# A change to a kernel

A Trainium2 kernel in raw Bass. Each change is traced through the code before it is run; then its result is given, and at the end why.

## The inputs

From the reference program:

~~~python
kernel_name = 'mk_cond_resid_d4_seqx_r8_7f0c8b'
~~~

The reference program's inputs, by name, type and shape:

~~~text
x: float32 [32, 32, 256]
itok_B_0_7: int32 [32]
itok_Bx257_0_4111: int32 [32, 257]
itok_B_37_3939: int32 [32]
itok_B_1_198: int32 [32]
itok_B_0_6: int32 [32]
L0_cond_weights: float32 [8, 32, 32]
L1_cond_Wq: float32 [256, 256]
L1_cond_Wk: float32 [128, 256]
L1_cond_Wv: float32 [128, 256]
L1_cond_Wo: float32 [256, 256]
L1_cond_q_norm_scale: float32 [32]
L1_cond_k_norm_scale: float32 [32]
L1_cond_k_blocks: float32 [4112, 4, 16, 32]
L1_cond_v_blocks: float32 [4112, 4, 16, 32]
L2_cond_weights: float32 [200, 32, 32]
L3_cond_W: float32 [256, 256]
L3_cond_A: float32 [8, 16, 256]
L3_cond_Bm: float32 [8, 256, 16]
L3_cond_scalings: float32 [8]
~~~

## The kernel

This version passes the check below.

~~~python
import concourse.bass as bass
from concourse import mybir
from contextlib import ExitStack
F32 = mybir.dt.float32
I32 = mybir.dt.int32
U32 = mybir.dt.uint32
ALU = mybir.AluOpType
ACT = mybir.ActivationFunctionType
AX_X = mybir.AxisListType.X
P = 128
B, T, D = 32, 32, 256
G, HPG, HD = 4, 2, 32
H = G * HPG
BLOCK, NBLK, NPHYS = 16, 257, 4112
WINDOW = 128
SCALE = 256.0 ** -0.5
EPS = 1e-6
NT = B * T // P
BPT = P // T
NS = WINDOW // BLOCK + 3
NW = 3
SP_ = NS * BLOCK
CH = (96, 80)
NU = NW * B
GB = 8
NG = B // GB
PG = 12 * GB
NR = NS * GB
NO = (NS - NW) * GB
KVW = 2 * G * HD
BIG = 1e30
PI = 3.1415925
TWO_PI = (6.28125, 0.0019350051879882812, 3.019916050561733e-07)
MAGIC = 12582912.0
_C = [("ident", 128), ("ones", 128), ("u1", NU), ("j0", NU), ("invf", 16), ("s8", NG + 1), ("b257", NG + 1), ("own", NG), ("t", 1),
      ("j1", NT), ("aid", 1), ("halfpi", 1)]
C_AT, NC_ = {}, 0
for _n, _w in _C:
    C_AT[_n] = (NC_, _w)
    NC_ += _w
_I = [("kvtok", NT), ("kvrow", NG + 1), ("kvb", B), ("subj", NT), ("cond", NT), ("adapt", B), ("row", NT)]
I_AT, NI_ = {}, 0
for _n, _w in _I:
    I_AT[_n] = (NI_, _w)
    NI_ += _w
NPOS = NT + NG + 1 + B
NMASK = WINDOW // BLOCK + 1
NA = BLOCK - 1 + T
HT = NT // 2
MR = 12
PR = 3
def program(nc, x, ints, consts, fdata, table, masks, kv, w0, w2, wqkv, wo, w3, ball, out):
    kv_new = nc.dram_tensor("kv_new", (NU, BLOCK * KVW), F32, kind="Internal").ap()
    v_win = nc.dram_tensor("v_win", (NG, NS, BLOCK, GB, P), F32, kind="Internal").ap()
    x_rows = x.rearrange("(i p) f -> p i f", p=P)
    out_rows = out.rearrange("(i p) f -> p i f", p=P)
    ctx = ExitStack()
    with ctx:
        def sb(name, shape, dt=F32):
            return ctx.enter_context(nc.sbuf_tensor(name, shape, dt))
        def pb(name, shape, dt=F32):
            return ctx.enter_context(nc.psum_tensor(name, shape, dt))
        def sem(name):
            return ctx.enter_context(nc.semaphore(name))
        cst = sb("cst", [P, NC_])
        ii = sb("ii", [P, NI_], I32)
        fd = sb("fd", [P, 65])
        xs = sb("xs", [P, NT, D])
        wqkv_sb = sb("wqkv_sb", [P, 2, 512])
        wo_sb = sb("wo_sb", [P, HPG, D])
        w3_sb = sb("w3_sb", [P, 2, 384])
        ball_sb = sb("ball_sb", [P, D])
        win = sb("win", [PG, NG, BLOCK * KVW])
        KT = sb("KT", [P, 2, GB, NS, BLOCK])
        qT = sb("qT", [P, B, HPG, T])
        mask = sb("mask", [P, MR, SP_])
        w0bd = sb("w0bd", [P, NT, P])
        w2bd = sb("w2bd", [P, NT, P])
        x0T = sb("x0T", [P, NT, 2, P])
        q = sb("q", [P, NT, H * HD])
        kvn = sb("kvn", [P, NT, KVW])
        sq = sb("sq", [P, HT, H * HD])
        yn = sb("yn", [P, HT, H * HD])
        tc_ = sb("tc_", [P, HT, H * HD])
        ts_ = sb("ts_", [P, HT, H * HD])
        st = sb("st", [P, 8, HT * H])
        cosT = sb("cosT", [P, NT, 16])
        sinT = sb("sinT", [P, NT, 16])
        sc1 = sb("sc1", [P, 4, 16])
        CC = sb("CC", [P, NT, 4, 16])
        SS = sb("SS", [P, NT, 4, 16])
        m3 = sb("m3", [P, B])
        ia = sb("ia", [P, 2, NPOS], I32)
        fa = sb("fa", [P, 2, NPOS])
        i0 = sb("i0", [P, NT], I32)
        i2 = sb("i2", [P, NT], I32)
        it = sb("it", [P, NG + 1], I32)
        fr = sb("fr", [P, 4, NG + 1])
        tb = sb("tb", [PG, NG + 1], I32)
        tbf = sb("tbf", [PG, NG + 1])
        tbk = sb("tbk", [PG, NG], I32)
        rep = sb("rep", [NU, 2, NU])
        wr = sb("wr", [P, 2, NU])
        wt = sb("wt", [P, 2, NW, NT])
        iov = sb("iov", [PG, NG], I32)
        isc = sb("isc", [P, NT], I32)
        im = sb("im", [P, B], I32)
        imf = sb("imf", [P, B])
        tk = sb("tk", [P, 8, NT])
        tw = sb("tw", [P, 2, 2, NT])
        tj = sb("tj", [P, NU])
        mx = sb("mx", [P, B, 2])
        nmx = sb("nmx", [P, B, 2])
        ssum = sb("ssum", [P, B, 2])
        rs = sb("rs", [P, B, 2])
        V = sb("V", [CH[0], 2, 2, GB, P])
        own = V[:, :, :, :, :].rearrange("p a c b f -> p (a c b f)")
        scratch = KT[:, :, :, :, :].rearrange("p a b s o -> p (a b s o)")
        m_a, m_b, m_c = (scratch[:, k * NT * NU:(k + 1) * NT * NU].rearrange("p (i u) -> p i u", u=NU)
                         for k in range(3))
        sm = sb("sm", [P, 2, 2, SP_])
        pr = sb("pr", [P, PR, 2, SP_])
        PT = sb("PT", [CH[0], 2, 2, 2, P])
        oT = sb("oT", [P, 2, HPG, P])
        x1 = sb("x1", [P, 2, D])
        x2T = sb("x2T", [P, 2, 2, P])
        xaT = sb("xaT", [P, 2, P])
        res = sb("res", [P, 2, D])
        def C(name):
            a, w = C_AT[name]
            return cst[:, a:a + w]
        def I(name):
            a, w = I_AT[name]
            return ii[:, a:a + w]
        ident = C("ident")
        ps = [pb(f"ps{i}", [P, 512]) for i in range(8)]
        PS_S, PS_P, PS_W, PS_Q, PS_O, PS_X, PS_Y = (0, 1), 2, 3, 4, 5, 6, 7
        names = ("ints consts fdata wqkv wo w3 ball tab pre it rep repp im tbz i0 i2 own tbk row cand pch trig sin rope idx "
                 "w0bd w2bd w3i x0p x0s kvp kve qp qe xtp xte sqs ss rt inv rot qtp qte wp we wev vst "
                 "scp smx nm ex rc pn ptp pte ob oe x1p x1e x2p x2e xap xae yp ye dch").split()
        S = {n: sem("s_" + n) for n in names}
        win_sem = [sem(f"s_win_{i}") for i in range(NG)]
        w0_sem = [sem(f"s_w0_{i}") for i in range(NT)]
        w2_sem = [sem(f"s_w2_{i}") for i in range(NT)]
        ov_sem = [sem(f"s_ov_{i}") for i in range(NG)]
        v_sem = [sem(f"s_v_{i}") for i in range(NG)]
        x_sem = [sem(f"s_x_{i}") for i in range(2)]
        tabown = sem("s_tabown")
        mask_sem = [sem(f"s_mask_{i}") for i in range(MR)]
        sc_sem = sem("s_sc")
        out_sem = [sem(f"s_out_{i}") for i in range(2)]
        block = ctx.enter_context(nc.Block())
        LAG_P, LAG_O = 2, 3
        def tail_tile(n, stage):
            m = n - LAG_O - stage
            return m // BPT if m >= 0 and m % BPT == BPT - 1 and m < B else None
        STEPS = B + LAG_O + 6
        WF = BLOCK // 4
        def window_fill_at(n):
            first = 1 if n < GB else GB - WF
            f = (n // GB + 1) * WF + n % GB - first
            return f if first <= n % GB < first + WF and n < B and f < NG * WF else None
        def window_bank(f):
            return (PS_W, PS_Q, PS_X, PS_Y)[f] if f < WF else PS_W
        X_FIRST = 4
        X_AT = {0: (4,), 2: (5, 6, 7)}
        Q_AT = {6: 4, 7: 5, 8: 6, 9: 7}
        def u_row(a, n=NT, m=NU):
            return a.unsqueeze(1).broadcast_to([P, n, m])
        def u_col(a, n=NT, m=NU):
            return a.unsqueeze(2).broadcast_to([P, n, m])
        off_b = fa[:, 1, NT + NG + 1:NPOS]
        def part(n):
            return (G if n < 2 else H), n % 2
        def rope_operands(n):
            nh, half = part(n)
            w, a = nh * HD, 2 if n < 2 else 0
            tiles = slice(HT * half, HT * half + HT)
            def heads(t):
                return t.rearrange("p i (h d) -> p i h d", d=HD)
            def table(t):
                return t[:, tiles, a:a + 2, :].rearrange("p i a d -> p i (a d)").unsqueeze(2)\
                    .broadcast_to([P, HT, nh, HD])
            return (heads((kvn if n < 2 else q)[:, tiles, 0:w]), heads(yn[:, :, 0:w]), heads(tc_[:, :, 0:w]),
                    heads(ts_[:, :, 0:w]), table(CC), table(SS),
                    st[:, 7, 0:nh * HT].rearrange("p (i h) -> p i h", h=nh).unsqueeze(3).broadcast_to([P, HT, nh, HD]))
        @block.sync
        def _(sp):
            sp.dma_start(ii[:, :], ints).then_inc(S["ints"], 16)
            sp.dma_start(cst[:, :], consts).then_inc(S["consts"], 16)
            for half in range(2):
                tiles = slice(HT * half, HT * half + HT)
                sp.dma_start(xs[:, tiles, :], x_rows[:, tiles, :]).then_inc(x_sem[half], 16)
            sp.wait_ge(S["own"], 16)
            sp.dma_start(kv_new, own).then_inc(S["pre"], 16)
            for g in range(NG):
                sp.wait_ge(ov_sem[g], 16)
                rows = win[:, g, :].rearrange("p (o c) -> p o c", c=KVW)[:, :, P:KVW]
                for s in range(NS):
                    sp.dma_start(v_win[g, s].rearrange("o b f -> b o f"), rows[GB * s:GB * s + GB])\
                        .then_inc(S["vst"], 16)
                sp.wait_ge(S["vst"], 16 * NS * (g + 1))
                if g >= 2:
                    sp.wait_ge(S["ob"], GB * (g - 1))
                v_rows = v_win[g].rearrange("s o b f -> (s o) (b f)")
                for c in range(2):
                    sp.dma_start(V[0:CH[c], g % 2, c, :, :].rearrange("p b f -> p (b f)"),
                                 v_rows[c * CH[0]:c * CH[0] + CH[c], :]).then_inc(v_sem[g], 16)
        @block.gpsimd
        def _(pool):
            def gather(dst, src, idx, s, **kw):
                pool.indirect_dma_start(out=dst, out_offset=None, in_=src,
                                        in_offset=bass.IndirectOffsetOnAxis(ap=idx, axis=0), **kw).then_inc(s, 16)
            def load_mask(b):
                if b >= MR:
                    pool.wait_ge(S["smx"], 2 * (b - MR + 1))
                gather(mask[:, b % MR, :], masks, im[:, b:b + 1], mask_sem[b % MR])
            def load_mix(wbd, w, idx, i, sems):
                gather(wbd[:, i, :], w, idx[:, i:i + 1], sems[i])
            def load_table(g):
                gather(tb[:, g:g + 1], table, it[0:PG, g:g + 1], tabown if g == NG else S["tab"],
                       bounds_check=B * NBLK - 1, oob_is_err=False)
            def load_window(g):
                gather(win[:, g, :], kv, tbk[:, g:g + 1], win_sem[g], bounds_check=NPHYS - 1, oob_is_err=False)
            placed = [0]
            def order(ins):
                placed[0] += 1
                ins.then_inc(S["pch"], 1)
                pool.wait_ge(S["pch"], placed[0])
            nc.gpsimd.memset(tb[:, :], 2 * NPHYS).then_inc(S["tbz"], 1)
            pool.wait_ge(S["i0"], 1)
            for i in range(2):
                load_mix(w0bd, w0, i0, i, w0_sem)
            pool.wait_ge(S["it"], 1)
            pool.wait_ge(S["tbz"], 1)
            load_table(NG)
            for i in range(2, 4):
                load_mix(w0bd, w0, i0, i, w0_sem)
            for g in range(NG):
                load_table(g)
            pool.wait_ge(tabown, 16)
            gather(own, kv, tb[:, NG:NG + 1], S["own"], bounds_check=NPHYS - 1, oob_is_err=False)
            for i in range(4, NT):
                load_mix(w0bd, w0, i0, i, w0_sem)
            pool.wait_ge(S["row"], 3)
            order(nc.gpsimd.tensor_tensor(tj[:, :].rearrange("p (k b) -> p k b", k=NW),
                                 C("j0").rearrange("p (k b) -> p k b", k=NW),
                                 off_b.unsqueeze(1).broadcast_to([P, NW, B]), ALU.subtract))
            order(nc.gpsimd.tensor_tensor(m_b[:, :, :], u_row(tj[:, :]), u_col(tk[:, 4, :]), ALU.add))
            nc.gpsimd.tensor_tensor(m_b[:, :, 0:B], m_b[:, :, 0:B], m_c[:, :, 0:B], ALU.mult)\
                .then_inc(S["cand"], 1)
            nc.gpsimd.tensor_tensor(m_b[:, :, 2 * B:NU], m_b[:, :, 2 * B:NU], m_c[:, :, 2 * B:NU], ALU.mult)\
                .then_inc(S["cand"], 1)
            pool.wait_ge(S["im"], 1)
            for b in range(2):
                load_mask(b)
            pool.wait_ge(S["tbk"], 1)
            load_window(0)
            for b in range(2, 4):
                load_mask(b)
            load_window(1)
            for b in range(4, 6):
                load_mask(b)
            pool.wait_ge(S["idx"], 1)
            pool.wait_ge(S["pre"], 16)
            for i in range(NT):
                pool.wait_ge(S["kve"], i + 1)
                pool.wait_ge(S["rot"], i // HT + 1)
                pool.indirect_dma_start(
                    out=kv_new.rearrange("u (o c) -> (u o) c", o=BLOCK),
                    out_offset=bass.IndirectOffsetOnAxis(ap=isc[:, i:i + 1], axis=0),
                    in_=kvn[:, i, :], in_offset=None,
                    bounds_check=NU * BLOCK - 1, oob_is_err=False).then_inc(sc_sem, 16)
            pool.wait_ge(sc_sem, 16 * NT)
            def residual_2(i):
                pool.wait_ge(w2_sem[i], 16)
                nc.gpsimd.tensor_tensor(w2bd[:, i, :], w2bd[:, i, :], ident, ALU.add).then_inc(S["w2bd"], 1)
            def overlay(g):
                pool.wait_ge(win_sem[g], 16)
                gather(win[:, g, :], kv_new, iov[:, g:g + 1], ov_sem[g], bounds_check=NU - 1, oob_is_err=False)
            overlay(0)
            overlay(1)
            raw, y, tc, tsn, cc, ss, inv = rope_operands(3)
            combine = nc.gpsimd.tensor_tensor
            pool.wait_ge(S["qe"], NT)
            pool.wait_ge(S["rot"], 3)
            combine(tc, raw, cc, ALU.mult)
            order(combine(tsn, raw, ss, ALU.mult))
            combine(y[:, :, :, 0:16], tc[:, :, :, 0:16], tsn[:, :, :, 16:32], ALU.subtract)
            order(combine(y[:, :, :, 16:32], tc[:, :, :, 16:32], tsn[:, :, :, 0:16], ALU.add))
            for b in range(6, 8):
                load_mask(b)
            pool.wait_ge(S["inv"], 4)
            combine(raw, y, inv, ALU.mult).then_inc(S["rot"], 1)
            for b in range(8, MR):
                load_mask(b)
            for i in range(4):
                load_mix(w2bd, w2, i2, i, w2_sem)
            pool.wait_ge(v_sem[0], 32)
            load_window(2)
            load_window(3)
            for i in range(4):
                residual_2(i)
            load_mix(w2bd, w2, i2, 4, w2_sem)
            load_mix(w2bd, w2, i2, 5, w2_sem)
            overlay(2)
            for b in range(MR, MR + 4):
                load_mask(b)
            overlay(3)
            load_mix(w2bd, w2, i2, 6, w2_sem)
            load_mix(w2bd, w2, i2, 7, w2_sem)
            for b in range(MR + 4, MR + 6):
                load_mask(b)
            for i in range(4, NT):
                residual_2(i)
            for b in range(MR + 6, B):
                load_mask(b)
        def acopy(dst, src):
            return nc.scalar.activation(dst, src, ACT.Copy)
        def window_out(f, copy):
            g, o = f // WF, 4 * (f % WF)
            engine = nc.scalar if copy is acopy else nc.vector
            engine.wait_ge(S["wp"], f + 1)
            copy(KT[:, g % 2, :, :, o:o + 4].rearrange("p b s o -> p o s b"),
                 ps[window_bank(f)][:, 0:4 * NR].rearrange("p (o s b) -> p o s b", o=4, b=GB))\
                .then_inc(S["we" if copy is acopy else "wev"], 1)
        @block.scalar
        def _(act):
            act.dma_start(wqkv_sb[:, :, :], wqkv).then_inc(S["wqkv"], 16)
            act.dma_start(fd[:, :], fdata).then_inc(S["fdata"], 16)
            act.wait_ge(S["trig"], 1)
            nc.scalar.activation(sinT[:, :, :], sinT[:, :, :], ACT.Sin).then_inc(S["sin"], 1)
            nc.scalar.activation(cosT[:, :, :], cosT[:, :, :], ACT.Sin, bias=C("halfpi"), scale=-1.0)\
                .then_inc(S["sin"], 1)
            act.dma_start(wo_sb[:, :, :], wo).then_inc(S["wo"], 16)
            act.dma_start(w3_sb[:, :, :], w3).then_inc(S["w3"], 16)
            act.dma_start(ball_sb[:, :], ball).then_inc(S["ball"], 16)
            def x0T_out(i):
                act.wait_ge(S["x0p"], i + 1)
                acopy(x0T[:, i, :, :].rearrange("p a b -> p (a b)"), ps[i % 2][:, 0:256]).then_inc(S["x0s"], 1)
            def squares(n):
                nh, half = part(n)
                tiles = slice(HT * half, HT * half + HT)
                if n >= 1:
                    act.wait_ge(S["ss"], n)
                src = kvn if n < 2 else q
                act.wait_ge(S["kve" if n < 2 else "qe"], HT * (half + 1))
                nc.scalar.activation(sq[:, :, 0:nh * HD], src[:, tiles, 0:nh * HD], ACT.Square).then_inc(S["sqs"], 1)
            def root(n):
                nh, _half = part(n)
                act.wait_ge(S["ss"], n + 1)
                nc.scalar.activation(st[:, 1, 0:nh * HT], st[:, 0, 0:nh * HT], ACT.Sqrt).then_inc(S["rt"], 1)
            def q_raw(i):
                act.wait_ge(S["qp"], i + 1)
                acopy(q[:, i, :], ps[4 + i % 2][:, 0:256]).then_inc(S["qe"], 1)
            def x0_out(i):
                act.wait_ge(S["xtp"], i + 1)
                acopy(xs[:, i, :], ps[6 + i % 2][:, 0:256]).then_inc(S["xte"], 1)
            x0T_out(0)
            for i in range(NT):
                if i == HT:
                    x0T_out(i)
                if i + 1 not in (HT, NT):
                    x0T_out(i + 1)
                act.wait_ge(S["kvp"], i + 1)
                acopy(kvn[:, i, :], ps[2 + i % 2][:, 0:KVW]).then_inc(S["kve"], 1)
                if i == HT - 1:
                    squares(0)
                    root(0)
            squares(1)
            for i in range(HT):
                q_raw(i)
            root(1)
            squares(2)
            for i in range(HT, NT):
                q_raw(i)
            root(2)
            squares(3)
            for i in range(X_FIRST):
                x0_out(i)
            for f in (0, 1):
                window_out(f, acopy)
            root(3)
            for n in range(STEPS):
                if (i := tail_tile(n, 5)) is not None:
                    act.wait_ge(S["yp"], i + 1)
                    if i >= 2:
                        act.wait_ge(out_sem[i % 2], 16 * (i // 2))
                    acopy(res[:, i % 2, :], ps[PS_Y][:, 0:256]).then_inc(S["ye"], 1)
                    act.wait_ge(S["ye"], i + 1)
                    act.dma_start(out_rows[:, i, :], res[:, i % 2, :]).then_inc(out_sem[i % 2], 16)
                m = n - LAG_P
                if 0 <= m < B:
                    act.wait_ge(S["ptp"], m + 1)
                    if m >= 2:
                        act.wait_ge(S["ob"], m - 1)
                    for c in range(2):
                        last = acopy(PT[0:CH[c], m % 2, c, :, :].rearrange("p b c -> p (b c)"),
                                     ps[PS_P][0:CH[c], 256 * c:256 * c + 256])
                    last.then_inc(S["pte"], 1)
                for i in X_AT.get(n, ()):
                    x0_out(i)
                if (f := window_fill_at(n)) is not None:
                    window_out(f, acopy)
                if n < B:
                    act.wait_ge(S["nm"], n + 1)
                    if n >= PR:
                        act.wait_ge(S["ptp"], n - PR + 1)
                    for p in range(2):
                        nc.scalar.activation(pr[:, n % PR, p, :], sm[:, n % 2, p, :], ACT.Exp,
                                             bias=nmx[:, n, p:p + 1], scale=SCALE,
                                             accum_out=ssum[:, n, p:p + 1]).then_inc(S["ex"], 1)
            for j in range(2):
                act.wait_ge(out_sem[j], 16 * NT // 2)
        @block.vector
        def _(dve):
            chain = [0]
            def link(ins):
                chain[0] += 1
                ins.then_inc(S["dch"], 1)
                dve.wait_ge(S["dch"], chain[0])
            v = nc.vector
            dve.wait_ge(S["ints"], 16)
            v.scalar_tensor_tensor(out=i0[:, :], in0=I("subj"), scalar=float(P), in1=I("row"), op0=ALU.mult,
                                   op1=ALU.add).then_inc(S["i0"], 1)
            v.scalar_tensor_tensor(out=i2[:, :], in0=I("cond"), scalar=float(P), in1=I("row"), op0=ALU.mult,
                                   op1=ALU.add).then_inc(S["i2"], 1)
            v.tensor_scalar(ia[:, 0, :], ii[:, 0:NPOS], 4, None, ALU.arith_shift_right)
            link(v.tensor_scalar(ia[:, 1, :], ii[:, 0:NPOS], 15, None, ALU.bitwise_and))
            link(v.tensor_copy(fa[:, :, :], ia[:, :, :]))
            slot_row = fa[:, 0, NT:NT + NG + 1]
            slot_b = fa[:, 0, NT + NG + 1:NPOS]
            off_tok = fa[:, 1, 0:NT]
            dve.wait_ge(S["consts"], 16)
            link(v.tensor_tensor(fr[:, 0, :], slot_row, C("s8"), ALU.add))
            link(v.tensor_scalar(fr[:, 0, :], fr[:, 0, :], 0.0, float(NBLK - 1), ALU.max, ALU.min))
            v.tensor_tensor(it[:, :], fr[:, 0, :], C("b257"), ALU.add).then_inc(S["it"], 1)
            ang, red = cosT, SS[:, :, 0, :]
            link(v.tensor_scalar(tk[:, 0, :], I("kvtok"), C("t"), None, ALU.add))
            link(v.tensor_tensor(ang[:, :, :], tk[:, 0, :].unsqueeze(2).broadcast_to([P, NT, 16]),
                                 C("invf").unsqueeze(1).broadcast_to([P, NT, 16]), ALU.mult))
            turns = CC[:, :, 0, :]
            link(v.tensor_scalar(turns, ang[:, :, :], 1.0 / 6.283185307179586, MAGIC, ALU.mult, ALU.add))
            link(v.tensor_scalar(turns, turns, MAGIC, None, ALU.subtract))
            src = ang[:, :, :]
            for piece in TWO_PI:
                link(v.scalar_tensor_tensor(out=red, in0=turns, scalar=-piece, in1=src,
                                            op0=ALU.mult, op1=ALU.add))
                src = red
            link(v.tensor_scalar(red, red, PI, -PI, ALU.min, ALU.max))
            v.tensor_copy(sinT[:, :, :], red)
            v.scalar_tensor_tensor(out=cosT[:, :, :], in0=red, scalar=-1.0, in1=red,
                                   op0=ALU.mult, op1=ALU.max).then_inc(S["trig"], 1)
            link(v.tensor_scalar(imf[:, :], slot_b, float(NMASK - 1), float(NA), ALU.min, ALU.mult))
            v.scalar_tensor_tensor(out=im[:, :], in0=off_b, scalar=C("t"), in1=imf[:, :],
                                   op0=ALU.add, op1=ALU.add).then_inc(S["im"], 1)
            def mixing(wbd, sems, i, name):
                dve.wait_ge(sems[i], 16)
                v.tensor_tensor(wbd[:, i, :], wbd[:, i, :], ident, ALU.add).then_inc(S[name], 1)
            for i in range(HT):
                mixing(w0bd, w0_sem, i, "w0bd")
            link(v.tensor_scalar(tk[:, 1, :], off_tok, C("t"), None, ALU.add))
            v.tensor_scalar(tk[:, 2, :], tk[:, 1, :], 15.5, None, ALU.is_gt)
            link(v.tensor_scalar(tk[:, 3, :], tk[:, 1, :], 31.5, None, ALU.is_gt))
            link(v.tensor_tensor(tk[:, 4, :], tk[:, 2, :], tk[:, 3, :], ALU.add))
            v.scalar_tensor_tensor(out=tk[:, 4, :], in0=tk[:, 4, :], scalar=-16.0, in1=tk[:, 1, :],
                                   op0=ALU.mult, op1=ALU.add).then_inc(S["row"], 1)
            dve.wait_ge(S["row"], 1)
            off_row, o_col = u_row(off_b, NT, B), u_col(tk[:, 4, :], NT, B)
            v.tensor_tensor(m_c[:, :, 0:B], o_col, off_row, ALU.is_ge).then_inc(S["row"], 1)
            v.tensor_tensor(m_c[:, :, 2 * B:NU], o_col, off_row, ALU.is_lt).then_inc(S["row"], 1)
            dve.wait_ge(S["fdata"], 16)
            link(v.tensor_scalar(sc1[:, :, :].rearrange("p a b -> p (a b)"), fd[:, 0:64], 1.0, None, ALU.add))
            v.tensor_scalar(m3[:, :], I("adapt"), C("aid"), fd[:, 64:65], ALU.is_equal, ALU.mult)
            dve.wait_ge(S["sin"], 2)
            for dst, src in ((CC, cosT), (SS, sinT)):
                ins = v.tensor_tensor(dst[:, :, :, :], src[:, :, :].unsqueeze(2).broadcast_to([P, NT, 4, 16]),
                                      sc1[:, :, :].unsqueeze(1).broadcast_to([P, NT, 4, 16]), ALU.mult)
            link(ins)
            def rope(n, stages=range(6)):
                raw, y, tc, tsn, cc, ss, inv = rope_operands(n)
                nh, _half = part(n)
                s = [st[:, k, 0:nh * HT] for k in range(8)]
                for stage in stages:
                    if stage == 0:
                        dve.wait_ge(S["sqs"], n + 1)
                        link(v.tensor_reduce(s[2].rearrange("p (i h) -> p i h", h=nh), sq[:, :, 0:nh * HD].rearrange("p i (h d) -> p i h d", d=HD), AX_X,
                                             ALU.add))
                        v.tensor_scalar(s[0], s[2], 1.0 / HD, EPS, ALU.mult, ALU.add).then_inc(S["ss"], 1)
                    elif stage == 1:
                        v.tensor_tensor(tc, raw, cc, ALU.mult)
                    elif stage == 2:
                        link(v.tensor_tensor(tsn, raw, ss, ALU.mult))
                    elif stage == 3:
                        v.tensor_tensor(y[:, :, :, 0:16], tc[:, :, :, 0:16], tsn[:, :, :, 16:32], ALU.subtract)
                        v.tensor_tensor(y[:, :, :, 16:32], tc[:, :, :, 16:32], tsn[:, :, :, 0:16], ALU.add)
                    elif stage == 4:
                        dve.wait_ge(S["rt"], n + 1)
                        link(v.reciprocal(s[3], s[1]))
                        link(v.tensor_tensor(s[4], s[3], s[3], ALU.mult))
                        link(v.tensor_tensor(s[5], s[4], s[0], ALU.mult))
                        link(v.tensor_scalar(s[6], s[5], -0.5, 1.5, ALU.mult, ALU.add))
                        v.tensor_tensor(s[7], s[3], s[6], ALU.mult).then_inc(S["inv"], 1)
                        if n < 3:
                            dve.wait_ge(S["inv"], n + 1)
                    else:
                        v.tensor_tensor(raw, y, inv, ALU.mult).then_inc(S["rot"], 1)
            def spread(k, src):
                v.tensor_scalar(rep[:, k, :], ident[0:NU, 0:NU], src, None, ALU.mult).then_inc(S["rep"], 1)
            def spread_out(k):
                dve.wait_ge(S["repp"], k + 1)
                link(v.tensor_copy(wr[:, k, :], ps[7][:, P * k:P * k + NU]))
            dve.wait_ge(tabown, 16)
            dve.wait_ge(S["tab"], 16 * NG)
            link(v.tensor_copy(tbf[:, :], tb[:, :]))
            v.tensor_tensor(tbk[:, :], tbf[:, 0:NG], C("own")[0:PG], ALU.add).then_inc(S["tbk"], 1)
            spread(0, tbf[:, NG:NG + 1])
            spread_out(0)
            link(v.tensor_tensor(m_a[0:PG, 0:NG + 1, :], u_row(wr[:, 0, :], NG + 1)[0:PG], tbf[:, :].unsqueeze(2)
                                 .broadcast_to([PG, NG + 1, NU]), ALU.is_equal))
            link(v.tensor_tensor(m_a[0:PG, 0:NG + 1, :], m_a[0:PG, 0:NG + 1, :], u_row(C("u1"), NG + 1)[0:PG],
                                 ALU.mult))
            link(v.tensor_reduce(fr[0:PG, 1, :], m_a[0:PG, 0:NG + 1, :], AX_X, ALU.max))
            spread(1, fr[0:PG, 1, NG:NG + 1])
            link(v.tensor_scalar(fr[0:PG, 2, :], fr[0:PG, 1, :], 0.5, 4096.0, ALU.is_lt, ALU.mult))
            v.scalar_tensor_tensor(out=iov[:, :], in0=fr[0:PG, 1, 0:NG], scalar=-1.0, in1=fr[0:PG, 2, 0:NG],
                                   op0=ALU.add, op1=ALU.add)
            rope(0, range(4))
            for i in range(HT, NT):
                mixing(w0bd, w0_sem, i, "w0bd")
            rope(0, range(4, 6))
            spread_out(1)
            for j in range(BPT):
                quarter = slice(32 * j, 32 * j + 32)
                ins = v.tensor_copy(wt[quarter, :, :, :],
                                    wr[quarter, :, :].rearrange("p a (k i j) -> p a k i j", k=NW, j=BPT)[:, :, :, :, j])
            link(ins)
            v.tensor_tensor(tw[:, 0, :, :], wt[:, :, 1, :], wt[:, :, 0, :], ALU.subtract)
            link(v.tensor_tensor(tw[:, 1, :, :], wt[:, :, 2, :], wt[:, :, 1, :], ALU.subtract))
            v.tensor_tensor(tw[:, 0, :, :], tw[:, 0, :, :], u_row(tk[:, 2, :], 2, NT), ALU.mult)
            link(v.tensor_tensor(tw[:, 1, :, :], tw[:, 1, :, :], u_row(tk[:, 3, :], 2, NT), ALU.mult))
            link(v.tensor_tensor(tw[:, 0, :, :], tw[:, 0, :, :], tw[:, 1, :, :], ALU.add))
            link(v.tensor_tensor(tw[:, 0, :, :], tw[:, 0, :, :], wt[:, :, 0, :], ALU.add))
            blk_tok, rep_tok = tw[:, 0, 0, :], tw[:, 0, 1, :]
            dve.wait_ge(S["cand"], 2)
            link(v.tensor_tensor(m_a[:, :, :], u_row(wr[:, 0, :]), u_col(blk_tok), ALU.is_equal))
            link(v.tensor_tensor(m_b[:, :, :], m_b[:, :, :], m_a[:, :, :], ALU.mult))
            link(v.tensor_reduce(tk[:, 5, :], m_b[:, :, :], AX_X, ALU.max))
            link(v.tensor_tensor(tk[:, 6, :], tk[:, 5, :], C("j1"), ALU.is_gt))
            link(v.scalar_tensor_tensor(out=tk[:, 7, :], in0=rep_tok, scalar=float(BLOCK), in1=tk[:, 4, :],
                                        op0=ALU.mult, op1=ALU.add))
            link(v.scalar_tensor_tensor(out=tk[:, 7, :], in0=tk[:, 6, :], scalar=65536.0, in1=tk[:, 7, :],
                                        op0=ALU.mult, op1=ALU.add))
            v.tensor_scalar(isc[:, :], tk[:, 7, :], -float(BLOCK), None, ALU.add).then_inc(S["idx"], 1)
            def q_out(i, bank):
                dve.wait_ge(S["qtp"], i + 1)
                v.tensor_copy(qT[:, BPT * i:BPT * i + BPT, :, :].rearrange("p b h t -> p h b t"),
                              ps[bank][:, 0:256].rearrange("p (h b t) -> p h b t", h=HPG, b=BPT))\
                    .then_inc(S["qte"], 1)
            for n in range(1, 3):
                rope(n)
            for i in range(HT):
                q_out(i, i % 2)
            rope(3, range(1))
            for f in (2, 3):
                window_out(f, v.tensor_copy)
            dve.wait_ge(S["w3"], 16)
            for c in range(2):
                v.tensor_tensor(w3_sb[:, c, c * P:(c + 1) * P], w3_sb[:, c, c * P:(c + 1) * P], ident, ALU.add)\
                    .then_inc(S["w3i"], 1)
            for n in range(STEPS):
                if (i := tail_tile(n, 1)) is not None:
                    dve.wait_ge(S["ob"], BPT * (i + 1))
                    v.tensor_copy(oT[:, i % 2, :, :].rearrange("p h (b t) -> p b h t", b=BPT),
                                  ps[PS_O][:, 0:256].rearrange("p (b h t) -> p b h t", b=BPT, h=HPG))\
                        .then_inc(S["oe"], 1)
                if (i := tail_tile(n, 2)) is not None:
                    dve.wait_ge(S["x1p"], i + 1)
                    v.tensor_tensor(x1[:, i % 2, :], ps[PS_X][:, 0:256], xs[:, i, :], ALU.add).then_inc(S["x1e"], 1)
                if (i := tail_tile(n, 3)) is not None:
                    dve.wait_ge(S["x2p"], i + 1)
                    v.tensor_copy(x2T[:, i % 2, :, :].rearrange("p a b -> p (a b)"), ps[PS_X][:, 256:512])\
                        .then_inc(S["x2e"], 1)
                if (i := tail_tile(n, 4)) is not None:
                    dve.wait_ge(S["xap"], i + 1)
                    v.tensor_tensor(xaT[:, i % 2, :].rearrange("p (b t) -> p b t", b=BPT),
                                    ps[PS_X][:, 0:P].rearrange("p (b t) -> p b t", b=BPT),
                                    m3[:, BPT * i:BPT * i + BPT].unsqueeze(2).broadcast_to([P, BPT, T]),
                                    ALU.mult).then_inc(S["xae"], 1)
                if n < B:
                    dve.wait_ge(S["scp"], n + 1)
                    dve.wait_ge(mask_sem[n % MR], 16 * (n // MR + 1))
                    if n >= 2:
                        dve.wait_ge(S["ex"], 2 * (n - 1))
                    for p in range(2):
                        v.tensor_tensor_reduce(
                            out=sm[:, n % 2, p, :], in0=ps[PS_S[p]][:, 0:SP_], in1=mask[:, n % MR, :],
                            scale=1.0, scalar=-3e38, op0=ALU.add, op1=ALU.max, accum_out=mx[:, n, p:p + 1])\
                            .then_inc(S["smx"], 1)
                    dve.wait_ge(S["smx"], 2 * (n + 1))
                    v.tensor_scalar(nmx[:, n, :], mx[:, n, :], -SCALE, None, ALU.mult).then_inc(S["nm"], 1)
                m = n - 1
                if 0 <= m < B:
                    dve.wait_ge(S["ex"], 2 * (m + 1))
                    v.reciprocal(rs[:, m, :], ssum[:, m, :]).then_inc(S["rc"], 1)
                    dve.wait_ge(S["rc"], m + 1)
                    v.tensor_tensor(pr[:, m % PR, :, :], pr[:, m % PR, :, :],
                                    rs[:, m, :].unsqueeze(2).broadcast_to([P, 2, SP_]), ALU.mult)\
                        .then_inc(S["pn"], 1)
                if n == 0:
                    rope(3, [4])
                if n in Q_AT:
                    q_out(Q_AT[n], PS_Q)
        @block.tensor
        def _(pe):
            mm = nc.tensor.matmul
            pe.wait_ge(S["consts"], 16)
            def replicate(k):
                pe.wait_ge(S["rep"], k + 1)
                mm(ps[7][:, P * k:P * k + NU], C("ones")[0:NU, :], rep[:, k, :], start=True, stop=True)\
                    .then_inc(S["repp"], 1)
            def x0(i):
                if i % HT == 0:
                    pe.wait_ge(x_sem[i // HT], 16)
                pe.wait_ge(S["w0bd"], i + 1)
                if i >= 2:
                    pe.wait_ge(S["x0s"], i - 1)
                for c in range(2):
                    last = mm(ps[i % 2][:, c * P:(c + 1) * P], xs[:, i, c * P:(c + 1) * P], w0bd[:, i, :],
                              start=True, stop=True)
                last.then_inc(S["x0p"], 1)
            def project(i, bank, cols, done):
                for c in range(2):
                    last = mm(ps[bank][:, 0:256], x0T[:, i, c, :], wqkv_sb[:, c, cols:cols + 256], start=(c == 0),
                              stop=(c == 1))
                last.then_inc(S[done], 1)
            x0(0)
            pe.wait_ge(S["wqkv"], 16)
            for i in range(NT):
                if i == HT:
                    x0(i)
                if i + 1 not in (HT, NT):
                    x0(i + 1)
                pe.wait_ge(S["x0s"], i + 1)
                if i >= 2:
                    pe.wait_ge(S["kve"], i - 1)
                project(i, 2 + i % 2, 256, "kvp")
                if i == 1:
                    replicate(0)
                if i == HT - 1:
                    replicate(1)
            for i in range(NT):
                if i >= 2:
                    pe.wait_ge(S["qe"], i - 1)
                project(i, 4 + i % 2, 0, "qp")
            def q_transpose(i, bank):
                pe.wait_ge(S["rot"], 3 + i // HT)
                for h in range(HPG):
                    last = nc.tensor.transpose(ps[bank][:, h * P:(h + 1) * P], q[:, i, h * P:(h + 1) * P], ident)
                last.then_inc(S["qtp"], 1)
            for i in range(HT):
                if i >= 2:
                    pe.wait_ge(S["qte"], i - 1)
                q_transpose(i, i % 2)
            def residual(i):
                if i == 1:
                    pe.wait_ge(S["idx"], 1)
                if i >= 2:
                    pe.wait_ge(S["xte"], i - 1)
                mm(ps[6 + i % 2][:, 0:256], w0bd[:, i, :], xs[:, i, :], start=True, stop=True).then_inc(S["xtp"], 1)
            for i in range(X_FIRST):
                residual(i)
            def window_fill(f):
                g, o = f // WF, 4 * (f % WF)
                if f % WF == 0:
                    pe.wait_ge(ov_sem[g], 16)
                if f in (2, 3):
                    pe.wait_ge(S["xte"], X_FIRST)
                if f >= WF:
                    pe.wait_ge(S["we"], max(1, f - 2))
                for k in range(4):
                    last = nc.tensor.transpose(ps[window_bank(f)][:, k * NR:(k + 1) * NR],
                                               win[0:NR, g, (o + k) * KVW:(o + k) * KVW + P], ident[0:NR, 0:NR])
                last.then_inc(S["wp"], 1)
            pe.wait_ge(S["qe"], NT)
            for f in range(WF):
                window_fill(f)
            pe.wait_ge(S["qte"], HT)
            def scores(b):
                if b % GB == 0:
                    pe.wait_ge(S["we"], WF * (b // GB + 1) - 2)
                    if b == 0:
                        pe.wait_ge(S["wev"], 2)
                if b == BPT * HT:
                    pe.wait_ge(S["qte"], NT)
                if b >= 1:
                    pe.wait_ge(S["smx"], 2 * b)
                for g in range(G):
                    rows = slice(32 * g, 32 * g + 32)
                    last = mm(ps[PS_S[g // 2]][64 * (g % 2):64 * (g % 2) + 64, 0:SP_],
                              qT[rows, b, :, :].rearrange("p h t -> p (h t)"),
                              KT[rows, b // GB % 2, b % GB, :, :].rearrange("p s o -> p (s o)"), start=True, stop=True)
                last.then_inc(S["scp"], 1)
            def p_transpose(b):
                pe.wait_ge(S["pn"], b + 1)
                if b >= 1:
                    pe.wait_ge(S["pte"], b)
                for c in range(2):
                    for p in range(2):
                        last = nc.tensor.transpose(ps[PS_P][0:CH[c], (2 * c + p) * P:(2 * c + p + 1) * P],
                                                   pr[:, b % PR, p, c * CH[0]:c * CH[0] + CH[c]], ident)
                last.then_inc(S["ptp"], 1)
            def pv(b):
                pe.wait_ge(S["pte"], b + 1)
                if b % GB == 0:
                    pe.wait_ge(v_sem[b // GB], 32)
                j = b % BPT
                if j == 0 and b >= BPT:
                    pe.wait_ge(S["oe"], b // BPT)
                for g in range(G):
                    for c in range(2):
                        last = mm(ps[PS_O][32 * g:32 * g + 32, 64 * j:64 * j + 64],
                                  V[0:CH[c], b // GB % 2, c, b % GB, 32 * g:32 * g + 32],
                                  PT[0:CH[c], b % 2, c, g // 2, 64 * (g % 2):64 * (g % 2) + 64],
                                  start=(c == 0), stop=(c == 1))
                last.then_inc(S["ob"], 1)
            def tail_x1(i):
                if i == 0:
                    pe.wait_ge(S["wo"], 16)
                pe.wait_ge(S["oe"], i + 1)
                if i >= 1:
                    pe.wait_ge(S["xae"], i)
                for h in range(HPG):
                    last = mm(ps[PS_X][:, 0:256], oT[:, i % 2, h, :], wo_sb[:, h, :], start=(h == 0),
                              stop=(h == HPG - 1))
                last.then_inc(S["x1p"], 1)
            def tail_x2(i):
                pe.wait_ge(S["x1e"], i + 1)
                pe.wait_ge(S["w2bd"], i + 1)
                for c in range(2):
                    last = mm(ps[PS_X][:, 256 + c * P:256 + (c + 1) * P], x1[:, i % 2, c * P:(c + 1) * P],
                              w2bd[:, i, :], start=True, stop=True)
                last.then_inc(S["x2p"], 1)
            def tail_xa(i):
                if i == 0:
                    pe.wait_ge(S["w3i"], 2)
                pe.wait_ge(S["x2e"], i + 1)
                for c in range(2):
                    last = mm(ps[PS_X][:, 0:P], w3_sb[:, c, 256:384], x2T[:, i % 2, c, :], start=(c == 0),
                              stop=(c == 1))
                last.then_inc(S["xap"], 1)
                if i >= 1:
                    pe.wait_ge(S["ye"], i)
                for c in range(2):
                    mm(ps[PS_Y][:, 0:256], x2T[:, i % 2, c, :], w3_sb[:, c, 0:256], start=(c == 0), stop=False)
            def tail_y(i):
                if i == 0:
                    pe.wait_ge(S["ball"], 16)
                pe.wait_ge(S["xae"], i + 1)
                mm(ps[PS_Y][:, 0:256], xaT[:, i % 2, :], ball_sb[:, :], start=False, stop=True)\
                    .then_inc(S["yp"], 1)
            for n in range(STEPS):
                if n < B:
                    scores(n)
                if 0 <= n - LAG_P < B:
                    p_transpose(n - LAG_P)
                for i in X_AT.get(n, ()):
                    residual(i)
                if (f := window_fill_at(n)) is not None:
                    window_fill(f)
                if n in Q_AT:
                    if n - 1 in Q_AT:
                        pe.wait_ge(S["qte"], Q_AT[n])
                    q_transpose(Q_AT[n], PS_Q)
                for stage, tail in ((1, tail_x1), (2, tail_x2), (3, tail_xa), (4, tail_y)):
                    if (i := tail_tile(n, stage)) is not None:
                        tail(i)
                if 0 <= n - LAG_O < B:
                    pv(n - LAG_O)
def _constants(np):
    p = np.arange(P)
    c = np.zeros((P, NC_), np.float32)
    def put(name, a):
        o, w = C_AT[name]
        c[:, o:o + w] = a
    put("ident", np.eye(P))
    u = np.arange(NU)
    put("ones", 1.0)
    put("u1", u + 1)
    put("j0", T * (u % B) + BLOCK * (u // B) + 1)
    half = HD // 2
    put("invf", np.float32(1.0) / np.float32(10000.0) ** (np.arange(half, dtype=np.float32) / np.float32(half)))
    slot = np.repeat((p // GB)[:, None], NG + 1, axis=1)
    slot[:, NG] = NS - NW + p // B
    batch = GB * np.arange(NG + 1)[None, :] + (p % GB)[:, None]
    batch[:, NG] = p % B
    put("s8", slot - WINDOW // BLOCK)
    put("b257", NBLK * batch + 65536 * (slot >= NS))
    put("own", 2 * NPHYS * ((p >= NO) & (p < NR))[:, None])
    put("t", (p % T)[:, None])
    put("j1", P * np.arange(NT)[None, :] + p[:, None] + 1)
    put("aid", (p // 16)[:, None])
    put("halfpi", np.pi / 2)
    return c
def _masks(np):
    s, a, rel = np.ogrid[0:NMASK, 0:NA, 0:SP_]
    seen = (rel > a) & (rel <= a + WINDOW) & (rel >= WINDOW - BLOCK * s)
    return np.where(seen, 0.0, -BIG).astype(np.float32).reshape(NMASK * NA, SP_)
def kernel(**inputs):
    import numpy as np
    import concourse.bacc as bacc
    from concourse.bass_utils import run_bass_kernel_spmd as run
    a = {k: np.asarray(v) for k, v in inputs.items()}
    def tok(v):
        return np.repeat(v.reshape(NT, BPT).T, T, axis=0)
    def row(v):
        return np.broadcast_to(v[None, :], (P, B))
    kvl = a["itok_B_37_3939"].astype(np.int32)
    ints = np.concatenate([tok(kvl), np.tile(kvl.reshape(NG, GB).T, (P // GB, 1)),
                           np.tile(kvl, BPT)[:, None], row(kvl),
                           tok(a["itok_B_0_7"].astype(np.int32)),
                           tok(a["itok_B_1_198"].astype(np.int32)), row(a["itok_B_0_6"].astype(np.int32)),
                           np.repeat(np.arange(P, dtype=np.int32)[:, None], NT, axis=1)], axis=1)
    kvc = np.empty((NPHYS, BLOCK, 2, G, HD), np.float32)
    kvc[:, :, 0] = a["L1_cond_k_blocks"].transpose(0, 2, 1, 3)
    kvc[:, :, 1] = a["L1_cond_v_blocks"].transpose(0, 2, 1, 3)
    fdata = np.concatenate([np.broadcast_to(a["L1_cond_q_norm_scale"][None, :], (P, HD)),
                            np.broadcast_to(a["L1_cond_k_norm_scale"][None, :], (P, HD)),
                            np.repeat(a["L3_cond_scalings"], 16)[:, None]], axis=1)
    def blocks(w):
        wide = np.zeros((w.shape[0], BPT, HD, BPT, HD), np.float32)
        for j in range(BPT):
            wide[:, j, :, j, :] = w
        return wide.reshape(-1, P)
    def split(w):
        return w.reshape(2, P, -1).transpose(1, 0, 2)
    wq = a["L1_cond_Wq"].reshape(G, HPG, HD, D).transpose(1, 0, 2, 3).reshape(H * HD, D)
    wqkv = split(np.concatenate([wq, a["L1_cond_Wk"], a["L1_cond_Wv"]], axis=0).T)
    wo = a["L1_cond_Wo"].T.reshape(G, HPG, HD, D).transpose(0, 2, 1, 3).reshape(P, HPG, D)
    w3 = split(np.concatenate([a["L3_cond_W"].T, a["L3_cond_A"].reshape(P, D).T], axis=1))
    arrays = {
        "x": a["x"].reshape(B * T, D), "ints": ints, "consts": _constants(np), "fdata": fdata,
        "table": a["itok_Bx257_0_4111"].astype(np.int32).reshape(B * NBLK, 1),
        "kv": kvc.reshape(NPHYS, BLOCK * KVW),
        "w0": blocks(a["L0_cond_weights"]), "w2": blocks(a["L2_cond_weights"]), "masks": _masks(np),
        "wqkv": wqkv, "wo": wo, "w3": w3,
        "ball": a["L3_cond_Bm"].transpose(0, 2, 1).reshape(P, D),
    }
    arrays = {k: np.ascontiguousarray(v) for k, v in arrays.items()}
    nc = bacc.Bacc("TRN2", target_bir_lowering=False, num_devices=1)
    aps = {k: nc.dram_tensor(k, v.shape, mybir.dt.from_np(v.dtype), kind="ExternalInput").ap()
           for k, v in arrays.items()}
    out = nc.dram_tensor("out", (B * T, D), F32, kind="ExternalOutput").ap()
    program(nc, aps["x"], aps["ints"], aps["consts"], aps["fdata"], aps["table"], aps["masks"], aps["kv"], aps["w0"], aps["w2"],
            aps["wqkv"], aps["wo"], aps["w3"], aps["ball"], out)
    r = run(nc, [arrays], core_ids=[0])
    return np.asarray(r.results[0]["out"]).reshape(B, T, D)
~~~

## The check

Each version is built for the chip and then run in the instruction-level simulator with its race detector on. The run must end, and the outputs must be finite and agree with the reference within bounds. A version can fail by a data race, a semaphore race, a deadlock, NaN or inf, wrong values, a read of memory that it has not written, or a refusal by the build. The simulator fills memory that was never written with NaN and refuses most reads of bytes that still belong to an earlier tile.

## Change 1, to the kernel above

~~~diff
--- before.py
+++ after.py
@@ -164,7 +164,7 @@
             return (PS_W, PS_Q, PS_X, PS_Y)[f] if f < WF else PS_W
         X_FIRST = 4
         X_AT = {0: (4,), 2: (5, 6, 7)}
-        Q_AT = {6: 4, 7: 5, 8: 6, 9: 7}
+        Q_AT = {5: 4, 9: 5, 13: 6, 17: 7}
         def u_row(a, n=NT, m=NU):
             return a.unsqueeze(1).broadcast_to([P, n, m])
         def u_col(a, n=NT, m=NU):
~~~

### Trace

1. The diff has one hunk. `Q_AT` goes from `{6: 4, 7: 5, 8: 6, 9: 7}` to `{5: 4, 9: 5, 13: 6, 17: 7}`. It touches the steps at which the PE runs `q_transpose(Q_AT[n], PS_Q)` and the DVE runs `q_out(Q_AT[n], PS_Q)`, so PSUM bank `ps[4]`, `qT` for batches 16 to 31, and semaphores `qtp` and `qte`. It also changes when the guard `if n - 1 in Q_AT: pe.wait_ge(S["qte"], Q_AT[n])` fires.

2. Constants: NT = 32*32/128 = 8, HT = 4, BPT = 4, GB = 8, B = 32, STEPS = 41. Before the main loop the DVE runs `q_out(i, i % 2)` for i = 0..3, so `qte` reaches 4. The PE has made `qtp` 4 by then.

3. First new transpose, n = 5, tile 4. Is its source ready? `q_transpose(4, 4)` waits `rot >= 3 + 4 // 4 = 4`. The fourth `rot` is the Pool's `combine(raw, y, inv, ALU.mult).then_inc(S["rot"], 1)`, gated by `inv >= 4`. That comes from `rope(3, [4])` on the DVE at n = 0. The Pool's preceding `load_mask(6)` and `load_mask(7)` are below MR = 12 and take no `smx` wait. Moving from step 6 to step 5 therefore creates no cycle.

4. Is `ps[4]` free at n = 5? Its last prior use is window fill f = 1 (`window_bank(1)` = PS_Q), read by the ACT in `window_out(1, acopy)`. `scores(0)` waits `we >= WF * 1 - 2 = 2`, which covers both ACT copies. Later fills, f >= 4, use PS_W. The bank is free.

5. Second transpose, n = 9, tile 5. The key 8 is absent, so the guard on `qte` does not fire. Could the PE overwrite `ps[4]` while `q_out(4)` reads it? The DVE ran `q_out(4)` at the end of its step 5. At n = 9 the PE has first passed `scores(9)`, which waits `smx >= 18`. Those increments include the two of DVE step 8, issued after `q_out(4)`. The Trainium skill's PSUM page gives VectorE as a strict FIFO queue, and the increments are attached to later engine instructions. So the read is finished before the write. At n = 13, `scores(13)` waits `smx >= 26`, from step 12, after `q_out(5)` at step 9. The lost guard opens no race here.

6. Now the consumers of `qT`. `scores(b)` for b = 0..15 reads tiles 0..3, covered by `pe.wait_ge(S["qte"], HT)` before it. For b = 16 the code has `if b == BPT * HT: pe.wait_ge(S["qte"], NT)`, that is `qte >= 8` at b = 16.

7. What is `qte` when the PE arrives at n = 16? The four early copies give 4. Step 5 adds one (5), step 9 adds one (6), and step 13 adds one (7). The only remaining increment is `q_out(7, PS_Q)` at DVE step 17, which waits `qtp >= 8`. The eighth `qtp` comes from `q_transpose(7, PS_Q)`, placed by the PE at n = 17, behind `scores(16)` in the PE's own stream.

8. Can anything else raise `qte`? Its only increment is in `q_out`, and that is called in the pre-loop and under `if n in Q_AT`. No other call exists. Under the old table all eight copies were issued by step 9, well before b = 16. With the new table the PE waits at n = 16 for 8 with 7 available.

9. Does the DVE get past by itself? At its step 16 it runs `dve.wait_ge(S["scp"], n + 1)`, needing 17, while `scores(16)` has not been issued, so `scp` stays at 16. The DVE stops before step 17, and even there `qtp` would be only 7. The ACT at n = 16 waits `nm >= 17`, which the DVE has not produced. All three stop, on every schedule.

10. The remaining places: the keys coincide with window fills or tails at some steps, but those use PS_W, PS_X and PS_Y, not bank 4. `X_AT` uses banks 6 and 7. No earlier failure appears, and shapes and operands are unchanged.

11. Weighing: the dropped `qte` guard closes through the `smx` wait in `scores`. The cycle `scores(16)` -> `qte` 8 -> `q_out(7)` -> `q_transpose(7)` behind `scores(16)` is certain. The forecast is that the kernel hangs at step 16.

Verdict before the run: it deadlocks (chance of passing: 2 in 100).

### Result

The version deadlocked.

~~~text
DeadlockException: Deadlock detected!
simulate(): machine quiescent with 5 timeline(s) still parked — deadlock:
  Core 0: PE waits for DVE, DVE waits for PE.
  Core 0: PE is stuck at I-1984 (EventSemaphore, just before kernel.py:700): s_qte (Sem142) is 7 and must be >= 8. DVE I-1264 (TensorCopy, kernel.py:557) would add 1, but comes 17 instructions after I-1241, where DVE is stuck.
  Core 0: DVE is stuck at I-1241 (EventSemaphore, just before kernel.py:596): s_scp (Sem147) is 16 and must be >= 17. PE I-1988 (Matmult, kernel.py:700) would add 1, but comes 4 instructions after I-1984, where PE is stuck; 15 more instructions would add to it.
  Core 0: ACT is stuck at I-653 (EventSemaphore, just before kernel.py:319): s_ptp (Sem153) is 14 and must be >= 15. PE I-1994 (Matmult, kernel.py:710) would add 1, but comes 9 instructions after I-1984, where PE is stuck; 17 more instructions would add to it.
  Core 0: PL is stuck at I-402 (RegisterMove, just before kernel.py:212): s_smx (Sem148) is 32 and must be >= 34. DVE I-2518 (ISA, kernel.py:596) would add 1, but comes 2 instructions after I-1241, where DVE is stuck; 31 more instructions would add to it.
  Core 0: SP is stuck at I-118 (DMACopy, kernel.py:207): s_ob (Sem155) is 13 and must be >= 16. PE I-2007 (Matmult, kernel.py:722) would add 1, but comes 20 instructions after I-1984, where PE is stuck; 18 more instructions would add to it.
~~~

## Trying a fix

Steps 6 to 9 found this: PE stands at `scores(16)` with `s_qte` 7 of 8, DVE with `s_scp` 16 of 17. A repair must ask per tile. The guard `n - 1 in Q_AT` likewise presumes adjacent keys, so it is mended too.

~~~diff
--- before.py
+++ after.py
@@ -692,6 +692,6 @@
                     if b == 0:
                         pe.wait_ge(S["wev"], 2)
-                if b == BPT * HT:
-                    pe.wait_ge(S["qte"], NT)
+                if b >= BPT * HT and b % BPT == 0:
+                    pe.wait_ge(S["qte"], b // BPT + 1)
                 if b >= 1:
                     pe.wait_ge(S["smx"], 2 * b)
@@ -770,6 +770,5 @@
                     window_fill(f)
                 if n in Q_AT:
-                    if n - 1 in Q_AT:
-                        pe.wait_ge(S["qte"], Q_AT[n])
+                    pe.wait_ge(S["qte"], Q_AT[n])
                     q_transpose(Q_AT[n], PS_Q)
                 for stage, tail in ((1, tail_x1), (2, tail_x2), (3, tail_xa), (4, tail_y)):
~~~

`scores` at 16, 20, 24 and 28 now needs `qte` of 5, 6, 7 and 8, which DVE steps 5, 9, 13 and 17 supply, always earlier. The unconditional guard needs 4, 5, 6 and 7 at PE steps 5, 9, 13 and 17, each already supplied, so it adds no cycle. Each batch reads only its own tile of `qT`. A fault beyond step 16 that the hang hid is the remaining risk, and a small one. Chance of passing: 94 in 100.

The patched version passed the check.

The run confirms that the per-tile counts in `scores` cure the cycle and that nothing failing lay beyond step 16; the patched version was not run on a chip. All keys of `Q_AT` stay, so no part of the change is given up. The sentence "A repair must ask per tile" is too strict: a wait for 7 at batch 16 and for 8 at batch 28 would break the same cycle, though that was not run. The unconditional guard on `qte` was not tested alone. Trace step 5 finds `ps[4]` already covered by `smx`, so that hunk is a precaution.

## Why change 1 failed

A wait for a count cannot be met when an increment that the count needs depends on work issued behind the wait in the same in-order stream. The rule comes from the code. The old keys kept `pe.wait_ge(S["qte"], NT)` at batch 16 safe: the last was 9. A chip would hang too; the Trainium skill's page on debugging hangs names unsatisfiable semaphore waits as a cause. Not run on a chip.

The trace in hindsight. Steps 6 to 8 decided it, and they hold.

Step 9 is false on one point: "The ACT at n = 16 waits `nm >= 17`". At that step m = 14, and ACT meets `act.wait_ge(S["ptp"], m + 1)` first, so it parks on `ptp`, as the message says; the `nm` wait comes later in the same step.

The failing run got past the transposes at loop steps 5, 9 and 13, so trace step 3 is right that the first move creates no cycle. The patched version's pass agrees with trace step 4 on the free bank. It does not test trace step 5, because the patched version waits on `qte` before each of these transposes. That step's sums hold in the code: `smx` 18 and 26 cover DVE steps 8 and 12.

To carry over. When a table moves producer work to later steps of a loop shared by several in-order engines, find each wait that counts this work and check that no increment it needs depends, through any engine, on work issued behind that wait in its own stream.
